# A change to a kernel

A Trainium2 kernel in raw Bass. Each change is traced through the code before it is run; then its result is given, and at the end why.

## The inputs

From the reference program:

~~~python
kernel_name = 'mk_macaron_d1_jaxref_r8_ea4a94'
~~~

The reference program's inputs, by name, type and shape:

~~~text
L0_attn_x: float32 [4, 1024, 128]
L0_attn_w_down_q: float32 [64, 128]
L0_attn_w_down_kv: float32 [64, 128]
L0_attn_w_up_q: float32 [1024, 64]
L0_attn_w_up_k: float32 [1024, 64]
L0_attn_w_up_v: float32 [1024, 64]
L0_attn_w_out: float32 [128, 1024]
L0_attn_ln_scale: float32 [128]
L0_attn_ln_bias: float32 [128]
L0_ffn_Wg: float32 [8, 128, 128]
L0_ffn_Wu: float32 [8, 128, 128]
L0_ffn_Wd: float32 [8, 128, 128]
L0_ffn_Wr: float32 [128, 8]
L0_ffn_temperature: float32 [1]
~~~

## The kernel

This version passes the check below. Parts that the changes do not touch are left out, as marked.

~~~python
from contextlib import ExitStack
import numpy as np
import concourse.bass as bass
from concourse import mybir
F32 = mybir.dt.float32
F16 = mybir.dt.float16
ALU = mybir.AluOpType
ACT = mybir.ActivationFunctionType
AX = mybir.AxisListType
B, S, D = 4, 1024, 128
H, DH = 16, 64
E, I = 8, 128
P = 128
T = B * S
NT = T // P
NQ = T // 512
# ... lines 17 to 22 stand in the diff
Z_LOW = float(np.log(ZONE_LOW / (1.0 - ZONE_LOW)))
MAX_SCALE = 64.0
def rope_tables():
    inv_freq = 1.0 / 10000.0 ** (np.arange(0, DH, 2, dtype=np.float32) / DH)
# ... lines 27 to 39 stand in the diff
        def sb(name, shape, dt=F32):
            return ctx.enter_context(nc.sbuf_tensor(name, shape, dt))
        def sem(name):
            return ctx.enter_context(nc.semaphore(name))
        ps = ctx.enter_context(nc.psum_tensor("ps", [P, 8, 512], F32))
        xg = sb("xg", [P, B + 2, TB, D])
# ... lines 46 to 52 stand in the diff
        w_ffn = {n: (sb(n + "_hi", [P, E, P], F16), sb(n + "_lo", [P, E, P], F16)) for n in ("wg", "wu", "wd")}
        wr_hi, wr_lo = sb("wr_hi", [P, E], F16), sb("wr_lo", [P, E], F16)
        rtemp = sb("rtemp", [P, 1])
        rev = sb("rev", [P, E])
        GT = (B + 2) * TB
        stat6 = sb("stat6", [P, 2, TB, 6])
        mean, var, m_sum, m_dif, v_sum = (sb(n, [P, 2, TB]) for n in ("mean", "var", "mean_sum", "mean_dif", "var_sum"))
        tanh_bias = sb("tanh_bias", [P, 2])
        rs0, rs1, root_tmp, rstd, nmr, rstd2, rr, nmrr, rstd_1 = (
            sb(n, [P, GT]) for n in ("var_eps", "minus_half_var", "root_tmp", "rstd", "minus_mean_rstd", "rstd2", "rstd_both",
                                     "minus_mean_both", "rstd_plus_1"))
        cq_t, ckv_t = xt_hi, xt_lo
        CV = 2 * DH + 1
# ... lines 66 to 76 stand in the diff
            words = n if dt is F32 else n // 2
            a = area[:, area_at[0]:area_at[0] + words]
            area_at[0] += words
            assert area_at[0] <= big, area_at
            return a if dt is F32 else a.bitcast(dt)
# ... lines 82 to 88 stand in the diff
        st_r = carve(E)
        staging_end = area_at[0]
        s_x = [sem(f"x_loaded_{n}") for n in range(B)]
        s_w = [sem(n + "_loaded") for n in ("wr", "wg", "wu", "wd")]
        s_up, s_small, s_rope = sem("up_w_loaded"), sem("small_loaded"), sem("rope_loaded")
        s_id, s_idz, s_c0 = sem("ident_ready"), sem("ident_zeroed"), sem("consts_ready")
        s_hi, s_lo, s_wc = sem("w_hi_done"), sem("w_lo_done"), sem("wc_product")
        s_wch, s_wcr = sem("wc_hi_done"), sem("wc_read")
        s_uph, s_upl, s_dnh, s_dnl = sem("up_hi_done"), sem("up_lo_done"), sem("down_hi_done"), sem("down_lo_done")
        s_rt = sem("rtemp_done")
        x_v = x.rearrange("(n p) d -> p n d", p=P)
        split = [(st_r, wr_hi[:], wr_lo[:])] + [(st[n], *(t[:].rearrange("p e i -> p (e i)") for t in w_ffn[n]))
                                                for n in ("wg", "wu", "wd")]
        def load_sync(sp):
            def load_x(c):
                sp.dma_start(xs[:, 8 * c:8 * c + 8, :], x_v[:, 8 * c:8 * c + 8, :]).then_inc(s_x[c], 16)
            load_x(0)
            sp.dma_start(st_r, wr).then_inc(s_w[0], 16)
            sp.dma_start(st["wg"].rearrange("p (e i) -> p e i", e=E), wg.rearrange("e d i -> d e i")).then_inc(s_w[1], 16)
            sp.dma_start(st["wu"].rearrange("p (e i) -> p e i", e=E), wu.rearrange("e d i -> d e i")).then_inc(s_w[2], 16)
            load_x(1)
            sp.dma_start(st["wd"].rearrange("p (e i) -> p e i", e=E), wd.rearrange("e i d -> i e d")).then_inc(s_w[3], 16)
            load_x(2)
            load_x(3)
            sp.dma_start(st_up, wup_in).then_inc(s_up, 16)
            sp.dma_start(cs[:], rope).then_inc(s_rope, 16)
        def load_scalar(act):
            act.dma_start(st_v.rearrange("p (j r) -> p j r", j=PAIRS), wuv.rearrange("(j p) r -> p j r", p=P)).then_inc(s_small, 16)
            act.dma_start(st_o.rearrange("p (j d) -> p j d", j=PAIRS), wo.rearrange("(j p) d -> p j d", p=P)).then_inc(s_small, 16)
# ... lines 118 to 122 left out
        def high_halves(act):
            for n, (src, hi, _) in enumerate(split):
                act.wait_ge(s_w[n], 16)
                nc.scalar.copy(hi, src).then_inc(s_hi, 1)
        def low_halves(pool):
            for n, (src, hi, lo) in enumerate(split):
                pool.wait_ge(s_w[n], 16)
                pool.wait_ge(s_hi, n + 1)
                nc.gpsimd.tensor_tensor(lo, src, hi, ALU.subtract).then_inc(s_lo, 1)
# ... lines 132 to 143 stand in the diff
            nc.vector.memset(tanh_bias[:, 0:1], (0.5 - CENTER) * 0.5 / 0.1).then_inc(s_c0, 1)
            nc.vector.memset(tanh_bias[:, 1:2], (0.5 - CENTER) * 0.5 / 0.3).then_inc(s_c0, 1)
            for e in range(E):
                nc.vector.memset(rev[:, e:e + 1], float(E - e)).then_inc(s_c0, 1)
            nc.vector.memset(xg[:, 0], 0.0).then_inc(s_c0, 1)
            nc.vector.memset(xg[:, B + 1], 0.0).then_inc(s_c0, 1)
            nc.vector.memset(mm[:], 0.0).then_inc(s_mmz, 1)
        def latent_out_product(pe):
            pe.wait_ge(s_small, 112)
            for hh in range(2):
                rows = slice(64 * hh, 64 * hh + 64)
# ... lines 155 to 159 left out
        wc_parts = [(slice(64 * hh, 64 * hh + 64), slice(4 * g, 4 * g + 4), 2 * hh + g) for hh in range(2) for g in range(2)]
        def latent_out_high(act):
            act.wait_ge(s_wc, 1)
            for rows, js, bank in wc_parts:
                nc.scalar.copy(wc_hi[rows, js, :], ps[rows, bank, :].rearrange("p (j d) -> p j d", d=D)).then_inc(s_wch, 1)
        def latent_out_low(v):
            for n, (rows, js, bank) in enumerate(wc_parts):
                v.wait_ge(s_wch, n + 1)
                nc.vector.tensor_tensor(wc_lo[rows, js, :], ps[rows, bank, :].rearrange("p (j d) -> p j d", d=D),
                                        wc_hi[rows, js, :], ALU.subtract).then_inc(s_wcr, 1)
        def up_high(act, w):
# ... lines 171 to 179 stand in the diff
        def down_low(v, n):
            k, r = n // 2, n % 2
            v.wait_ge(s_dnh, n + 1)
            nc.vector.tensor_tensor(wd2[:, k, 1, 64 * r:64 * r + 64], st_dn[:, 64 * k:64 * k + 64],
                                    wd2[:, k, 0, 64 * r:64 * r + 64], ALU.subtract).then_inc(s_dnl, 1)
        def inverse_root(link, v_eps, minus_half, root, tmp):
            i32 = mybir.dt.int32
            link(lambda: nc.vector.tensor_scalar(root.bitcast(i32), v_eps.bitcast(i32), -0.5, float(0x5F3759DF), ALU.mult, ALU.add))
            link(lambda: nc.vector.tensor_scalar(minus_half, v_eps, -0.5, None, ALU.mult))
            for _ in range(3):
                link(lambda: nc.vector.tensor_tensor(tmp, root, root, ALU.mult))
# ... lines 191 to 193 left out
        def chain(v, s, p, count):
            at = [0]
            def link(make, back=1):
                done = p * count + (at[0] + 1 - back)
                if done > 0:
                    v.wait_ge(s, done)
# ... lines 200 to 202 left out
        def norm(v, g, s_chain, s_done, twice=False):
# ... lines 204 to 208 left out
            kind = 1 if twice else 0
            m_, var_, ms, md, vs = (t[:, kind, :] for t in (mean, var, m_sum, m_dif, v_sum))
            m_e, v_e_, m_o, v_o_ = (stat6[:, kind, :, c] for c in (1, 2, 4, 5))
            def stats(n):
                xj = xg[:, bass.ds(g, 1), n, :].rearrange("p b d -> p (b d)")
                at[0] += 1
                nc.vector.bn_stats(stat6[:, kind, n, :], xj).then_inc(s_chain, 1)
# ... lines 216 to 231 left out
            def last():
# ... lines 233 to 236 left out
                nc.vector.scalar_tensor_tensor(nm, m_, -1.0, rt, ALU.mult, ALU.mult).then_inc(s_done, 1)
# ... lines 238 to 241 left out
        qk = {n: carve(4 * S, F16).rearrange("p (u h n) -> p u h n", u=2, h=2) for n in ("Q1", "K1")}
# ... lines 243 to 246 left out
        s_qz = sem("qk_zeroed")
        def clear(v, n):
            if n > 8:
                v.wait_ge(s_qz, 8)
                nc.vector.memset(qk["K2"][64:65, (n - 9) // 2, (n - 9) % 2, :], -MAX_SCALE).then_inc(s_qz, 1)
                return
            if n < 8:
                t_ = qk[("Q2", "K2")[n // 4]][:, (n // 2) % 2, n % 2, :]
            else:
                t_ = cx
            nc.vector.memset(t_, 0.0).then_inc(s_qz, 1)
        area_at[0] = here
        p32_even = carve(2 * 1024).rearrange("p (s n) -> p s n", s=2)
# ... lines 260 to 270 stand in the diff
        mt = carve(2 * P, F16).rearrange("p (a n) -> p a n", a=2)
        rsum = carve(4)
        mm = sb("max_columns", [P, 2, P])
        s_mf, s_mr = sem("misc_filled"), sem("misc_read")
        s_rc, s_rh, s_rl = sem("rotated_sum"), sem("rotated_hi"), sem("rotated_lo")
        s_sq, s_sk = sem("q_stacked"), sem("k_stacked")
        s_mm, s_mmz, s_mrow = sem("max_columns_done"), sem("max_columns_zeroed"), sem("max_row_stored")
        s_s, s_e32, s_e16, s_ea = sem("scores"), sem("exp_f32"), sem("exp_hi"), sem("exp_f32_in_place")
        s_pd, s_pp = sem("p_lo_dve"), sem("p_lo_pool")
        s_pv, s_rs, s_cx = sem("pv"), sem("row_sums_inverted"), sem("context")
        s_oh = sem("context_T_hi")
        def ffn(name):
# ... lines 283 to 287 left out
            h_hi = carve(2 * 512, F16).rearrange("p (s n) -> p s n", s=2)
            h_lo = carve(2 * 512, F16).rearrange("p (s n) -> p s n", s=2)
            wt = carve(2 * 512, F16).rearrange("p (s n) -> p s n", s=2)
            z, th, w, fb, t0, t1, oh, fbm = (
# ... lines 292 to 298 left out
            first = name == "f1"
            s_ch, s_rstd = sem(name + "_norm_chain"), sem(name + "_rstd")
            s_xn, s_xT, s_xhi, s_xlo = (sem(name + n) for n in ("_xn", "_xT", "_xT_hi", "_xT_lo"))
            s_z, s_zr, s_th, s_tt, s_ex = (sem(name + n) for n in ("_logits", "_logits_read", "_tanh", "_tanh_dist", "_abs_tanh"))
            s_rc, s_routed = sem(name + "_route_chain"), sem(name + "_route_done")
            s_wr, s_wt, s_wz = sem(name + "_w_rows"), sem(name + "_w_rows_stored"), sem(name + "_w_rows_zeroed")
            s_g, s_u, s_wb = (sem(name + n) for n in ("_gate", "_up", "_wbcast"))
            s_si, s_gu, s_hw = sem(name + "_silu"), sem(name + "_gate_up"), sem(name + "_h")
            s_hh, s_hl, s_dn = sem(name + "_h_hi"), sem(name + "_h_lo"), sem(name + "_down")
            s_y0, s_y = sem(name + "_y_zeroed"), sem(name + "_y_added")
# ... lines 309 to 313 left out
            with nc.Block() as block:
                @block.sync
                def _(sp):
                    if first:
                        load_sync(sp)
                        sp.wait_ge(s_rope, 16)
                    else:
                        o_v = out.rearrange("(n p) d -> p n d", p=P)
                        for b_ in range(B):
                            for a in range(2):
                                if b_ < B - 1 and a == 0:
                                    continue
                                sp.wait_ge(s_y, 2 * b_ + (3 if a else 2))
                                n0 = TB * b_ + (4 * a if b_ == B - 1 else 0)
                                n1 = TB * b_ + 4 * (a + 1)
                                sp.dma_start(o_v[:, n0:n1, :], xs[:, n0:n1, :]).then_inc(s_out, 16)
                        sp.wait_ge(s_out, (B + 1) * 16)
                @block.tensor
                def _(pe):
                    def transpose(p, a):
                        pe.wait_ge(s_xn, 2 * p + (a + 1))
                        if a == 1:
                            pe.wait_ge(s_xlo, 2 * p + 1)
                        elif p > 0:
                            pe.wait_ge(s_y, 2 * p - 1)
                        for j in range(4):
                            last = nc.tensor.transpose(ps[:, 7, P * j:P * j + P], xn[:, a, j, :], ident[:])
                        last.then_inc(s_xT, 1)
                    def router(p):
                        pe.wait_ge(s_xlo, 2 * p + 2)
                        for j in range(TB):
                            cols = bass.ds(p * S + P * j, P)
# ... lines 346 to 361 left out
                    def gate_up(i, t, k):
                        e, b = k % E, k % 2
                        cols = bass.ds(t * S + 512 * (k // E), 512)
                        for w_h, w_l, bank, read, done in ((g_hi, g_lo, 0, s_si, s_g), (u_hi, u_lo, 2, s_gu, s_u)):
                            if not (t == 0 and k < 2):
                                pe.wait_ge(read, i - 1 if read is s_si else i)
# ... lines 368 to 370 left out
                            nc.tensor.matmul(o, w_l[:, e, :], xt_hi[:, cols], start=False, stop=True).then_inc(done, 1)
# ... lines 372 to 378 left out
                    def down(i, t, k, last_turn):
# ... lines 380 to 389 left out
                        for j in range(4):
                            o = ps[:, 6 + k // E, P * j:P * j + P]
                            cols = slice(P * j, P * j + P)
# ... lines 393 to 398 left out
                    def turn(t, last):
                        for k in range(16):
# ... lines 401 to 410 left out
                            if not last and k in (13, 14):
                                weight_rows(t + 1, k - 13)
                            if ahead:
# ... lines 414 to 420 stand in the diff
                        pe.wait_ge(s_lo, 1)
                    router(0)
                    if first:
# ... lines 424 to 435 left out
                def _(act):
# ... lines 437 to 446 left out
                    def hi(p, a):
                        act.wait_ge(s_xT, 2 * p + (a + 1))
                        nc.scalar.copy(xt_hi[:, bass.ds(p * S + 512 * a, 512)], ps[:, 7, :]).then_inc(s_xhi, 1)
# ... lines 450 to 460 left out
                    def rows(p, a):
                        act.wait_ge(s_wr, 2 * p + (a + 1))
                        nc.scalar.copy(wt[0:2 * E, a, :], ps[0:2 * E, 6, :]).then_inc(s_wt, 1)
# ... lines 464 to 468 left out
                    def turn(t, last):
                        for k in range(16):
# ... lines 471 to 475 left out
                            nc.scalar.copy(h_hi[:, k % 2, :], hw[:, k % 2, :]).then_inc(s_hh, 1)
# ... lines 477 to 506 left out
                    rows(0, 0)
                    rows(0, 1)
                    turns(turn)
                @block.gpsimd
                def _(pool):
                    def turn(t, last):
                        for k in range(16):
                            i = t * 16 + k
                            pool.wait_ge(s_hh, i + 1)
# ... lines 516 to 523 stand in the diff
                    if first:
                        low_halves(pool)
                    pool.sem_inc(s_hl, 2)
                    turns(turn)
                @block.vector
                def _(v):
                    def lo(p, a):
                        v.wait_ge(s_xhi, 2 * p + (a + 1))
                        cols = bass.ds(p * S + 512 * a, 512)
                        nc.vector.tensor_tensor(xt_lo[:, cols], ps[:, 7, :], xt_hi[:, cols], ALU.subtract).then_inc(s_xlo, 1)
                    def logits(p):
                        v.wait_ge(s_z, p + 1)
                        nc.vector.tensor_scalar(z, ps[:, 7, 0:TB * E].rearrange("p (t e) -> p t e", e=E), rtemp[:, 0:1],
                                                None, ALU.mult).then_inc(s_zr, 1)
# ... lines 538 to 541 left out
                    def route(p):
# ... lines 543 to 579 left out
                        def low_half():
                            assert at[0] == ROUTE_LINKS, at
                            v.wait_ge(s_rc, p * ROUTE_LINKS + ROUTE_LINKS)
                            tt(whl[:, :, 1, :], w, whl[:, :, 0, :], ALU.subtract).then_inc(s_routed, 1)
                        return parts + [low_half]
                    def add_y(t, a):
# ... lines 586 to 588 left out
                        nc.vector.scalar_tensor_tensor(xq, y_, 0.5, xq, ALU.mult, ALU.add).then_inc(s_y, 1)
                    def turn(t, last):
# ... lines 591 to 624 left out
                        for k in range(16):
# ... lines 626 to 628 left out
                            nc.vector.tensor_tensor(gu[:, b, :], gate[:, b, :], ps[:, 2 + b, :], ALU.mult).then_inc(s_gu, 1)
# ... lines 630 to 634 left out
                            nc.vector.tensor_tensor(hw[:, b, :], gu[:, b, :], ps[:, 4 + b, :], ALU.mult).then_inc(s_hw, 1)
# ... lines 636 to 671 left out
        s_out = sem("out_written")
        s_an, s_ann = sem("attention_norm_chain"), sem("attention_norms")
# ... lines 674 to 680 left out
        s_yr, s_yn, s_yT = sem("y_residual"), sem("yn_done"), sem("yT_done")
        s_h32, s_hhi, s_hlo = sem("h32_done"), sem("hT_hi"), sem("hT_lo")
        s_lat, s_lhi, s_llo = sem("latents_product"), sem("latents_hi"), sem("latents_lo")
        with nc.Block() as block:
            @block.vector
            def _(v):
# ... lines 687 to 691 left out
                for q in range(NQ + 1):
                    some_norm(3)
                    if q < NQ:
# ... lines 695 to 697 left out
                        nc.vector.tensor_scalar(h32[:, q % 2, :], ps[:, q % 2, :], lnsb[:, 0:1], lnsb[:, 1:2],
                                                ALU.mult, ALU.add).then_inc(s_h32, 1)
                        some_norm(3)
                        v.wait_ge(s_yn, q + 1)
                        for n in range(4 * q, 4 * q + 4):
                            nc.vector.tensor_scalar(xs[:, n, :], xs[:, n, :], rstd_1[:, TB + n:TB + n + 1], nmr[:, TB + n:TB + n + 1],
                                                    ALU.mult, ALU.add).then_inc(s_yr, 1)
                            some_norm(1)
                    if q >= 1:
                        p, cols, bank = q - 1, slice(512 * q - 512, 512 * q), 2 + 3 * ((q - 1) % 2)
                        for k, dst in enumerate((cq_t, ckv_t)):
                            v.wait_ge(s_lhi, 3 * p + k + 1)
                            nc.vector.tensor_tensor(dst[64:128, cols], ps[64:128, bank + k, :], dst[64:128, cols],
                                                    ALU.subtract).then_inc(s_llo, 1)
                        v.wait_ge(s_lhi, 3 * p + 3)
                        cvt = cv_all[:, 4 * p:4 * p + 4, :]
                        nc.vector.tensor_tensor(cvt[:, :, DH + 1:CV], ps[:, bank + 2, 0:256].rearrange("p (t r) -> p t r", r=DH),
                                                cvt[:, :, 0:DH], ALU.subtract).then_inc(s_llo, 1)
            @block.gpsimd
            def _(pool):
                for q in range(NQ):
# ... lines 719 to 722 left out
                    nc.gpsimd.tensor_tensor(hh_lo[:, q % 2, :], h32[:, q % 2, :], hh_hi[:, q % 2, :],
                                            ALU.subtract).then_inc(s_hlo, 1)
            @block.scalar
            def _(act):
# ... lines 727 to 736 left out
                def latents(q):
                    cols, bank = slice(512 * q, 512 * q + 512), 2 + 3 * (q % 2)
                    for k, dst in enumerate((cq_t, ckv_t)):
                        act.wait_ge(s_lat, 3 * q + k + 1)
                        nc.scalar.copy(dst[:, cols], ps[:, bank + k, :]).then_inc(s_lhi, 1)
                    act.wait_ge(s_lat, 3 * q + 3)
                    nc.scalar.copy(cv_all[:, 4 * q:4 * q + 4, 0:DH],
                                   ps[:, bank + 2, 0:256].rearrange("p (t r) -> p t r", r=DH)).then_inc(s_lhi, 1)
                normed(0)
                for q in range(NQ):
# ... lines 747 to 751 left out
                    nc.scalar.copy(hh_hi[:, q % 2, :], h32[:, q % 2, :]).then_inc(s_hhi, 1)
# ... lines 753 to 756 left out
            def _(pe):
# ... lines 758 to 765 left out
                for q in range(NQ):
                    if q + 1 < NQ:
                        transposes(q + 1)
                    bank = 2 + 3 * (q % 2)
# ... lines 770 to 773 left out
                    for k in range(2):
                        for m, (w_, a_) in enumerate(((0, a_hi), (0, a_lo), (1, a_hi))):
                            last = nc.tensor.matmul(ps[:, bank + k, :], wd2[:, k, w_, :], a_, start=(m == 0), stop=(m == 2))
                        last.then_inc(s_lat, 1)
                    for j in range(4):
                        cols = slice(P * j, P * j + P)
                        for m, (a_, w_) in enumerate(((a_hi, 0), (a_hi, 1), (a_lo, 0))):
# ... lines 781 to 805 stand in the diff
            for u in range(UNITS):
                left = UNITS - 1 - u
                unit(u, u % 2, left, n, n % 2)
                n += sum(len(items(s, left)) for s in range(STEPS))
            return n
        with nc.Block() as block:
            @block.tensor
            def _(pe):
                def misc(item, u, k, n, par, ot_read=None):
                    kind, off, hd, i = item
                    w, slot = u + off, (k + off) % 2
                    bank = ps[:, 6 + par, :]
# ... lines 818 to 839 stand in the diff
                            last = nc.tensor.transpose(bank[:, P * t:P * t + P], cx[:, 4 * i + t, :], ident[:])
                    else:
                        pe.wait_ge(s_oh, u * 2 + (i + 1))
                        pe.wait_ge(s_mr, ot_read[i])
                        for t in range(4):
                            a = [c_[:, 4 * i + t, :] for c_ in (cxt_hi, cxt_lo)]
                            for m, (x_, y_) in enumerate(((0, 0), (0, 1), (1, 0))):
                                last = nc.tensor.matmul(bank[:, P * t:P * t + P], a[x_], (wc_hi, wc_lo)[y_][:, w % PAIRS, :],
                                                        start=(t == 0 and m == 0), stop=(m == 2), skip_group_check=True)
                    last.then_inc(s_mf, 1)
                def scores(u, k, s, kk):
                    hd, qh, kt = s // 8, (s // 4) % 2, 2 * (s % 4) + kk
                    if s % 8 == 0 and kk == 0:
                        pe.wait_ge(s_mrow, (u * 2 + (hd + 2)) * 16)
                    o = ps[:, 2 * (s % 2) + kk, :]
                    keys, qs = slice(P * kt, P * kt + P), slice(512 * qh, 512 * qh + 512)
                    nc.tensor.matmul(o, qk["K1"][:, k, hd, keys], qk["Q1"][:, k, hd, qs], start=True, stop=False)
                    return nc.tensor.matmul(o, qk["K2"][:, k, hd, keys], qk["Q2"][:, k, hd, qs], start=False, stop=True)
                def pv(u, k, s, kk):
# ... lines 859 to 867 left out
                    for j in range(4):
                        c = 512 * kk + P * j
                        o = ps[:, 4 + (s // 4) % 2, (DH + 1) * j:(DH + 1) * (j + 1)]
                        first = kt == 0 and j == 0
                        nc.tensor.matmul(o, p_hi[:, s % 4, c:c + P], latents[:, 0:DH + 1], start=first, stop=False,
                                         skip_group_check=True)
                        nc.tensor.matmul(o[:, 0:DH], p_hi[:, s % 4, c:c + P], latents[:, DH + 1:CV], start=False,
                                         stop=False, skip_group_check=True)
                        last = nc.tensor.matmul(o, p_lo[:, s % 4, c:c + P], latents[:, 0:DH + 1], start=False,
                                                stop=(kt == 7), skip_group_check=True)
                    return last
# ... lines 879 to 887 stand in the diff
                        g = u * STEPS + s
                        work = []
                        if s + 2 < STEPS or left >= 1:
                            t, v_, k_ = ((s + 2), u, k) if s + 2 < STEPS else (s + 2 - STEPS, u + 1, 1 - k)
# ... lines 892 to 894 left out
                            def even_half0(t=t, v_=v_, k_=k_):
                                both_read()
                                scores(v_, k_, t, 0)
                            def even_half1(t=t, v_=v_, k_=k_):
                                scores(v_, k_, t, 1).then_inc(s_s, 1)
# ... lines 900 to 902 left out
                            def odd_half0(t=t, v_=v_, k_=k_, g=g):
                                pe.wait_ge(s_pd, (g + 1) // 2)
                                scores(v_, k_, t, 0).then_inc(s_s, 1)
# ... lines 906 to 919 left out
                pv(UNITS - 1, (UNITS - 1) % 2, STEPS - 1, 0)
                pv(UNITS - 1, (UNITS - 1) % 2, STEPS - 1, 1).then_inc(s_pv, 1)
                for m, item in enumerate(after):
                    misc(item, UNITS, 0, n + m, (n + m) % 2, [n + 1, n + 2])
            @block.vector
            def _(v):
                def misc(item, u, k, n, par):
                    kind, off, hd, i = item
                    w = u + off
# ... lines 929 to 939 stand in the diff
                        if i == 15:
                            v.wait_ge(s_mr, n + 1)
                            nc.vector.tensor_reduce(mm[:, hd, 0:8], mx[:, hd].rearrange("p k q -> p q k"), AX.X,
                                                    ALU.max).then_inc(s_mm, 1)
# ... lines 944 to 950 stand in the diff
                        nc.vector.tensor_copy(cxt_hi[:, c_, :], both).then_inc(s_oh, 1)
                        v.wait_ge(s_oh, u * 2 + (i + 1))
                        nc.vector.tensor_tensor(cxt_lo[:, c_, :], both, cxt_hi[:, c_, :], ALU.subtract).then_inc(s_mr, 1)
                    else:
                        grp = (u + (off + PAIRS)) // PAIRS
                        xo = xg[:, bass.ds(grp, 1), 4 * i:4 * i + 4, :].rearrange("p b t d -> p (b t) d")
                        nc.vector.tensor_tensor(xo, xo, bank.rearrange("p (t d) -> p t d", d=D), ALU.add).then_inc(s_mr, 1)
                def low(g, s):
                    v.wait_ge(s_ea, (g + 1) // 2)
                    v.wait_ge(s_e16, g + 1)
                    nc.vector.tensor_tensor(p_lo[:, s % 4, 0:512], ps[:, 2, :], p_hi[:, s % 4, 0:512],
                                            ALU.subtract).then_inc(s_pd, 1)
                def prologue():
                    v.sem_inc(s_cx, 2)
                    for n, item in enumerate(before):
                        misc(item, 0, 0, n, n % 2)
# ... lines 967 to 973 stand in the diff
                    v.wait_ge(s_pv, u * STEPS + (4 * grp + 4))
                    v.wait_ge(s_cx, u * 4 + (grp + 2))
                    nc.vector.reciprocal(rsum, o[:, :, DH]).then_inc(s_rs, 1)
                    v.wait_ge(s_rs, u * 4 + (grp + 1))
                    nc.vector.tensor_tensor(cx[:, 4 * qh:4 * qh + 4, DH * hd:DH * hd + DH], o[:, :, 0:DH],
                                            rsum.unsqueeze(2).broadcast_to([P, 4, DH]), ALU.mult).then_inc(s_cx, 1)
                def unit(u, k, left, n, par):
                    for s in range(STEPS):
                        todo = items(s, left)
# ... lines 983 to 996 left out
            def _(act):
                def exps(g, s):
                    act.wait_ge(s_s, g + 1)
# ... lines 1000 to 1003 left out
                    if s % 2 == 0:
                        nc.scalar.activation(p32_even[:, (s // 2) % 2, :], sc, ACT.Exp, scale=0.125).then_inc(s_e32, 1)
                    else:
# ... lines 1007 to 1028 stand in the diff
                def low(g, s):
                    pool.wait_ge(s_e32, g + 1)
                    pool.wait_ge(s_e16, g + 1)
# ... lines 1032 to 1076 stand in the diff
                def prologue():
                    sp.sem_inc(s_mrow, 16)
                    stack(0, 0)
                    stack(1, 1)
                    max_row(0, 0, read_before[("M", 0, 0, 0)])
                def unit(u, k, left, n, par):
                    sp.wait_ge(s_mr, n)
                    max_row(k, 1, n + read_by(("M", 0, 1, 0), left))
                    if left >= 1:
                        max_row(1 - k, 0, n + read_by(("M", 1, 0, 0), left))
                    if left >= 2:
                        sp.wait_ge(s_s, (u + 1) * STEPS)
# ... lines 1089 to 1112 left out
~~~

## The check

Each version is built for the chip and then run in the instruction-level simulator with its race detector on. The run must end, and the outputs must be finite and agree with the reference within bounds. A version can fail by a data race, a semaphore race, a deadlock, NaN or inf, wrong values, a read of memory that it has not written, or a refusal by the build. The simulator fills memory that was never written with NaN and refuses most reads of bytes that still belong to an earlier tile.

## Change 1, to the kernel above

~~~diff
--- before.py
+++ after.py
@@ -17,6 +17,8 @@
 TB = S // P
 PAIRS = H // 2
 UNITS = B * PAIRS
+GROUPS = UNITS // 2
+HALF = H * DH // 2
 EPS = 1e-5
 ZONE_LOW = float(0.5 - np.log(4.0 / 3.0))
 CENTER = float(1.0 / np.e)
@@ -27,13 +29,9 @@
     freqs = np.outer(np.arange(S, dtype=np.float32), inv_freq)
     cos = np.concatenate([np.cos(freqs), np.cos(freqs)], -1)[:, ::2]
     sin = np.concatenate([np.sin(freqs), np.sin(freqs)], -1)[:, ::2]
-    sign = np.where(np.arange(DH) % 2 == 0, -1.0, 1.0)[:, None]
-    c = np.repeat(cos.T, 2, axis=0)
-    s = np.repeat(sin.T, 2, axis=0) * sign
-    return np.stack([np.tile(c, (2, 1)), np.tile(s, (2, 1))], 1).astype(np.float32)
+    return np.stack([np.tile(cos.T[:DH // 2], (4, 1)), np.tile(sin.T[:DH // 2], (4, 1))], 1).astype(np.float32)
 def up_columns(wq, wk):
-    swap = np.arange(H * DH) ^ 1
-    four = np.stack([w[:, i] for w in (np.transpose(wq), np.transpose(wk)) for i in (np.arange(H * DH), swap)], 1)
+    four = np.stack([np.transpose(w)[:, i::2] for w in (wq, wk) for i in range(2)], 1)
     return np.concatenate([four, four], 0)
 def build(nc, x, wg, wu, wd, wr, temp, wdq, wdkv, wup_in, wuv, wo, lns, lnb, rope, out):
     with ExitStack() as ctx:
@@ -46,7 +44,6 @@
         xs = xg[:, 1:B + 1].rearrange("p b t d -> p (b t) d")
         ident = sb("ident", [P, P])
         ident16 = sb("ident16", [P, P], F16)
-        ident_64th = sb("ident_64th", [P, P])
         rows_sum = sb("rows_sum", [P, E], F16)
         xt_hi = sb("xt_hi", [P, T], F16)
         xt_lo = sb("xt_lo", [P, T], F16)
@@ -66,11 +63,11 @@
         cv_all = sb("cv_all", [P, NT, CV], F16)
         wc_hi = sb("wc_hi", [P, PAIRS, D], F16)
         wc_lo = sb("wc_lo", [P, PAIRS, D], F16)
-        wup = sb("wup", [P, 4, 2, H * DH], F16)
+        wup = sb("wup", [P, 4, 2, HALF], F16)
         wd2 = sb("wd2", [P, 2, 3, P], F16)
         lnsb = sb("lnsb", [P, 2])
         cs = sb("cs", [P, 2, S])
-        big = 26 * 1024
+        big = 30 * 1024
         area = sb("area", [P, big])
         area_at = [0]
         def carve(n, dt=F32):
@@ -82,7 +79,7 @@
         FFN_WORDS = 9 * 1024
         area_at[0] = FFN_WORDS
         st = {n: carve(E * P) for n in ("wg", "wu", "wd")}
-        st_up = carve(4 * H * DH).rearrange("p (w n) -> p w n", w=4)
+        st_up = carve(4 * HALF).rearrange("p (w n) -> p w n", w=4)
         st_v = carve(PAIRS * DH)
         st_o = carve(PAIRS * D)
         st_dn = carve(2 * P)
@@ -132,12 +129,11 @@
         def identities(pool):
             nc.gpsimd.memset(ident[:], 0.0).then_inc(s_idz, 1)
             nc.gpsimd.memset(ident16[:], 0.0).then_inc(s_idz, 1)
-            nc.gpsimd.memset(ident_64th[:], 0.0).then_inc(s_idz, 1)
-            pool.wait_ge(s_idz, 3)
-            for m, value in ((ident, 1.0), (ident16, 1.0), (ident_64th, 1.0 / MAX_SCALE)):
-                nc.gpsimd.affine_select(out=m[:], in_=m[:], compare_op=ALU.not_equal, fill=value, base=0,
+            pool.wait_ge(s_idz, 2)
+            for m in (ident, ident16):
+                nc.gpsimd.affine_select(out=m[:], in_=m[:], compare_op=ALU.not_equal, fill=1.0, base=0,
                                         pattern=[[-1, P]], channel_multiplier=1).then_inc(s_id, 1)
-            pool.wait_ge(s_id, 3)
+            pool.wait_ge(s_id, 2)
             nc.gpsimd.tensor_tensor(rows_sum[:], ident16[:, 0:E], ident16[:, E:2 * E], ALU.add).then_inc(s_id, 1)
             nc.gpsimd.memset(cv_all[:, :, DH:DH + 1], 1.0).then_inc(s_c0, 1)
         def constants(v):
@@ -171,9 +167,8 @@
             act.wait_ge(s_up, 16)
             nc.scalar.copy(wup[:, w, 0, :], st_up[:, w, :]).then_inc(s_uph, 1)
         def up_low(pool, n):
-            w, cols = n // 2, slice(512 * (n % 2), 512 * (n % 2) + 512)
-            pool.wait_ge(s_uph, w + 1)
-            nc.gpsimd.tensor_tensor(wup[:, w, 1, cols], st_up[:, w, cols], wup[:, w, 0, cols], ALU.subtract).then_inc(s_upl, 1)
+            pool.wait_ge(s_uph, n + 1)
+            nc.gpsimd.tensor_tensor(wup[:, n, 1, :], st_up[:, n, :], wup[:, n, 0, :], ALU.subtract).then_inc(s_upl, 1)
         def down_high(act, n):
             k, r = n // 2, n % 2
             nc.scalar.copy(wd2[:, k, 0, 64 * r:64 * r + 64], st_dn[:, 64 * k:64 * k + 64]).then_inc(s_dnh, 1)
@@ -260,11 +255,11 @@
         p32_odd = carve(2 * 512).rearrange("p (s n) -> p s n", s=2)
         p_hi = carve(4 * 1024, F16).rearrange("p (s n) -> p s n", s=4)
         p_lo = carve(4 * 1024, F16).rearrange("p (s n) -> p s n", s=4)
-        ra = carve(2 * 512).rearrange("p (s n) -> p s n", s=2)
-        rb = carve(2 * 512).rearrange("p (s n) -> p s n", s=2)
-        rc = carve(2 * 512).rearrange("p (s n) -> p s n", s=2)
-        r_hi = carve(4 * 512, F16).rearrange("p (c n) -> p c n", c=4)
-        r_lo = carve(4 * 512, F16).rearrange("p (c n) -> p c n", c=4)
+        ra = carve(4 * 512).rearrange("p (s c n) -> p s c n", s=2, c=2)
+        rb = carve(4 * 512).rearrange("p (s c n) -> p s c n", s=2, c=2)
+        rc = carve(4 * 512).rearrange("p (s c n) -> p s c n", s=2, c=2)
+        r_hi = carve(12 * 512, F16).rearrange("p (b h c n) -> p b h c n", b=3, h=2, c=2)
+        r_lo = carve(12 * 512, F16).rearrange("p (b h c n) -> p b h c n", b=3, h=2, c=2)
         cxt_hi = carve(S, F16).rearrange("p (t n) -> p t n", t=TB)
         cxt_lo = carve(S, F16).rearrange("p (t n) -> p t n", t=TB)
         mx = carve(2 * 16).rearrange("p (a k q) -> p a k q", a=2, k=2)
@@ -414,7 +409,7 @@
                                 weight(i + 2, t2, k2)
                     pe.sem_inc(s_dn, 2)
                     if first:
-                        pe.wait_ge(s_id, 4)
+                        pe.wait_ge(s_id, 3)
                     transpose(0, 0)
                     transpose(0, 1)
                     if first:
@@ -516,8 +511,8 @@
                             pool.wait_ge(s_dn, i + 1)
                             nc.gpsimd.tensor_tensor(h_lo[:, k % 2, :], hw[:, k % 2, :], h_hi[:, k % 2, :],
                                                     ALU.subtract).then_inc(s_hl, 1)
-                            if first and last and 3 <= k < 11:
-                                up_low(pool, k - 3)
+                            if first and last and k in (3, 5, 7, 9):
+                                up_low(pool, k // 2 - 1)
                     if first:
                         identities(pool)
                     nc.gpsimd.memset(wt, 0.0).then_inc(s_wz, 1)
@@ -781,25 +776,36 @@
                             last = nc.tensor.matmul(ps[:, bank + 2, DH * j:DH * j + DH], a_[:, cols], wd2[:, 1, w_, 0:DH],
                                                     start=(j == 0 and m == 0), stop=(m == 2), skip_group_check=True)
                     last.then_inc(s_lat, 1)
-        ROT_SUM, ROT_HI, ROT_LO = (5, 7, 11, 13), (6, 8, 12, 14), (7, 9, 13, 15)
+        SUMS, CASTS, LOWS = {1: (6, 0), 3: (6, 1), 9: (7, 0), 11: (7, 1)}, {4: 6, 12: 7}, {5: (6, 0), 7: (6, 1), 13: (7, 0), 15: (7, 1)}
+        CHUNKS = 4 * GROUPS
         STEPS = 16
         def tiles(kind, off, hd, *span):
             return [(kind, off, hd, i) for i in range(*span)]
-        letters = {"a": tiles("A", 0, 1, 10, 16), "b": tiles("A", 1, 0, 16), "c": tiles("A", 1, 1, 10), "r": tiles("R", 2, 0, 8),
+        letters = {"a": tiles("A", 0, 1, 10, 16), "b": tiles("A", 1, 0, 16), "c": tiles("A", 1, 1, 10),
+                   "r": [("R", n, 0, i) for n in (7, 8) for i in range(2)],
                    "T": tiles("OT", -1, 0, 2), "P": tiles("OP", -1, 0, 2), "m": tiles("M", 0, 1, 1), "n": tiles("M", 1, 0, 1)}
         plan = {s: [letters[c].pop(0) for c in step] for s, step in enumerate(
-            "aa aaa aT Tmrb rb Prbb rbb Pbbb bb rbbb rbb rccn rc ccc cc cc".split())}
+            "aa aaaa Tm Tbb Pb Pbbb rb rbb bb bbbb bcn ccc c ccc rc rc".split())}
         assert not any(letters.values())
-        letters = {"r": tiles("R", 0, 0, 8), "s": tiles("R", 1, 0, 8), "a": tiles("A", 0, 0, 16), "m": tiles("M", 0, 0, 1),
+        letters = {"r": [("R", n, 0, i) for n in range(7) for i in range(2)], "a": tiles("A", 0, 0, 16), "m": tiles("M", 0, 0, 1),
                    "b": tiles("A", 0, 1, 10)}
-        before = [letters[c].pop(0) for c in "rrrrrrrrssssaaaaaassaaaaaassaaaambbbbbbbbbb"]
+        before = [letters[c].pop(0) for c in "rrrrrrrrrraaaaaarraaaaaarraaaambbbbbbbbbb"]
         assert not any(letters.values())
         read_before = {item: n + 1 for n, item in enumerate(before)}
         after = [("OT", -1, 0, 0), ("OT", -1, 0, 1), ("OP", -1, 0, 0), ("OP", -1, 0, 1)]
         def items(s, left):
-            return [i for i in plan[s] if i[1] <= left]
+            u = UNITS - 1 - left
+            return [i for i in plan[s] if (2 * u + i[1] < CHUNKS if i[0] == "R" else i[1] <= left)]
         def read_by(item, left):
             return [i for s in range(STEPS) for i in items(s, left)].index(item) + 1
+        def buffer_of(c):
+            return ((c // 4) % 2, 2)[(c // 2) % 2], c % 2
+        def rotation_read(c):
+            if c < 7:
+                return read_before[("R", c, 0, 1)]
+            u = (c - 7) // 2
+            n = len(before) + sum(len(items(s, UNITS - 1 - v)) for v in range(u) for s in range(STEPS))
+            return n + read_by(("R", c - 2 * u, 0, 1), UNITS - 1 - u)
         def run_units(prologue, unit):
             prologue()
             n = len(before)
@@ -818,22 +824,23 @@
                     if n >= 2:
                         pe.wait_ge(s_mr, n - 1)
                     if kind == "R":
-                        c, half_, sw = i // 2, (i // 2) % 2, i % 2
-                        which = 2 * (c // 2) + sw
-                        j0, t0 = P * (w % PAIRS), S * (w // PAIRS) + 512 * half_
-                        src = (cq_t, ckv_t)[c // 2][:, t0:t0 + 512]
+                        c = 2 * u + off
+                        kind_, half_ = (c // 2) % 2, c % 2
+                        which = 2 * kind_ + i
+                        j0, t0 = P * ((c // 4) % 4), S * (c // 16) + 512 * half_
+                        src = (cq_t, ckv_t)[kind_][:, t0:t0 + 512]
                         nc.tensor.matmul(bank, wup[:, which, 0, j0:j0 + P], src, start=True, stop=False)
                         last = nc.tensor.matmul(bank, wup[:, which, 1, j0:j0 + P], src, start=False, stop=True)
                     elif kind == "A":
                         if i == 0 and hd == 0:
-                            pe.wait_ge(s_sq, (w + 1) * 96)
-                            pe.wait_ge(s_sk, (w + 1) * 96)
+                            pe.wait_ge(s_sq, (w + 1) * 192)
+                            pe.wait_ge(s_sk, (w + 1) * 192)
                         qt, kh = i // 2, i % 2
                         last = nc.tensor.matmul(bank, qk["Q1"][:, slot, hd, P * qt:P * qt + P],
                                                 qk["K1"][:, slot, hd, 512 * kh:512 * kh + 512], start=True, stop=True)
                     elif kind == "M":
                         pe.wait_ge(s_mm, w * 2 + (hd + 1))
-                        last = nc.tensor.matmul(bank[:, 0:P], mm[:, hd, :], ident_64th[:], start=True, stop=True)
+                        last = nc.tensor.transpose(bank[:, 0:P], mm[:, hd, :], ident[:])
                     elif kind == "OT":
                         pe.wait_ge(s_cx, u * 4 + 2)
                         for t in range(4):
@@ -879,9 +886,10 @@
                 def prologue():
                     for n, item in enumerate(before):
                         misc(item, 0, 0, n, n % 2)
-                    for s in range(2):
-                        scores(0, 0, s, 0)
-                        scores(0, 0, s, 1).then_inc(s_s, 1)
+                        if n == len(before) - 6:
+                            for s in range(2):
+                                scores(0, 0, s, 0)
+                                scores(0, 0, s, 1).then_inc(s_s, 1)
                 def unit(u, k, left, n, par):
                     ot_read = [n + read_by(("OT", -1, 0, i), left) for i in range(2)]
                     for s in range(STEPS):
@@ -929,11 +937,12 @@
                     bank = ps[:, 6 + par, :]
                     v.wait_ge(s_mf, n + 1)
                     if kind == "R":
-                        c, half_, sw = i // 2, (i // 2) % 2, i % 2
-                        if not (w == 0 and c < 2):
-                            v.wait_ge(s_rc, w * 4 + (c - 1))
-                        nc.vector.tensor_tensor((ra, rb)[sw][:, c % 2, :], bank, cs[:, sw, 512 * half_:512 * half_ + 512],
-                                                ALU.mult).then_inc(s_mr, 1)
+                        c = 2 * u + off
+                        cos, sin = (cs[:, t, 512 * (c % 2):512 * (c % 2) + 512] for t in range(2))
+                        if c >= 2:
+                            v.wait_ge(s_rc, 2 * (c - 1))
+                        nc.vector.tensor_tensor(ra[:, c % 2, i, :], bank, cos, ALU.mult)
+                        nc.vector.tensor_tensor(rb[:, c % 2, 1 - i, :], bank, sin, ALU.mult).then_inc(s_mr, 1)
                     elif kind == "A":
                         qt, kh = i // 2, i % 2
                         nc.vector.tensor_reduce(mx[:, hd, kh, qt:qt + 1], bank, AX.X, ALU.max).then_inc(s_mr, 1)
@@ -944,7 +953,7 @@
                     elif kind == "M":
                         if w > 0:
                             v.wait_ge(s_mrow, (w * 2 + hd) * 16)
-                        nc.vector.tensor_copy(mt[0:8, hd, :], bank[0:8, 0:P]).then_inc(s_mr, 1)
+                        nc.vector.tensor_scalar(mt[0:8, hd, :], bank[0:8, 0:P], 1.0 / MAX_SCALE, None, ALU.mult).then_inc(s_mr, 1)
                     elif kind == "OT":
                         c_ = slice(4 * i, 4 * i + 4)
                         both = bank.rearrange("p (t n) -> p t n", t=4)
@@ -967,7 +976,8 @@
                         if n % 2 == 1 and 3 <= n < 11:
                             c = (n - 3) // 2
                             v.wait_ge(s_rh, c + 1)
-                            nc.vector.tensor_tensor(r_lo[:, c, :], rc[:, c % 2, :], r_hi[:, c, :], ALU.subtract).then_inc(s_rl, 1)
+                            b_, h_ = buffer_of(c)
+                            nc.vector.tensor_tensor(r_lo[:, b_, h_], rc[:, c % 2], r_hi[:, b_, h_], ALU.subtract).then_inc(s_rl, 2)
                 def context(u, grp):
                     hd, qh = grp // 2, grp % 2
                     o = ps[:, 4 + grp % 2, 0:4 * (DH + 1)].rearrange("p (t r) -> p t r", r=DH + 1)
@@ -1007,22 +1017,25 @@
                         nc.scalar.activation(p32_odd[:, (s // 2) % 2, :], ps[:, 3, :], ACT.Exp, scale=0.125).then_inc(s_e32, 1)
                         act.wait_ge(s_e16, g + 1)
                         nc.scalar.activation(ps[:, 2, :], ps[:, 2, :], ACT.Exp, scale=0.125).then_inc(s_ea, 1)
-                def rot_hi(w, c):
-                    act.wait_ge(s_rc, w * 4 + (c + 1))
-                    if w > 0:
-                        act.wait_ge((s_sq, s_sk)[c // 2], w * 96)
-                    nc.scalar.copy(r_hi[:, c, :], rc[:, c % 2, :]).then_inc(s_rh, 1)
+                def rot_hi(c):
+                    act.wait_ge(s_rc, 2 * (c + 1))
+                    group, kind = c // 4, (c // 2) % 2
+                    if kind == 0 and group >= 2:
+                        act.wait_ge(s_sq, (2 * group - 2) * 192)
+                    if kind == 1 and group >= 1:
+                        act.wait_ge(s_sk, (2 * group) * 192)
+                    b_, h_ = buffer_of(c)
+                    nc.scalar.copy(r_hi[:, b_, h_], rc[:, c % 2]).then_inc(s_rh, 1)
                 def prologue():
-                    for w in range(2):
-                        for c in range(4):
-                            rot_hi(w, c)
+                    for c in range(6):
+                        rot_hi(c)
                     exps(0, 0)
                 def unit(u, k, left, n, par):
                     for s in range(STEPS):
                         if s + 1 < STEPS or left >= 1:
                             exps(u * STEPS + (s + 1), (s + 1) % STEPS)
-                        if left >= 2 and s in ROT_HI:
-                            rot_hi(u + 2, ROT_HI.index(s))
+                        if s in CASTS and 2 * u + CASTS[s] < CHUNKS:
+                            rot_hi(2 * u + CASTS[s])
                 run_units(prologue, unit)
             @block.gpsimd
             def _(pool):
@@ -1032,45 +1045,53 @@
                     c0, src = (512, p32_odd) if s % 2 else (0, p32_even)
                     nc.gpsimd.tensor_tensor(p_lo[:, s % 4, c0:], src[:, (s // 2) % 2, :], p_hi[:, s % 4, c0:],
                                             ALU.subtract).then_inc(s_pp, 1)
-                def rot_sum(w, c, read):
-                    pool.wait_ge(s_mr, read)
-                    if not (w == 0 and c < 2):
-                        pool.wait_ge(s_rl, 4 if w == 1 and c == 0 else w * 4 + (c - 1))
-                    nc.gpsimd.tensor_tensor(rc[:, c % 2, :], ra[:, c % 2, :], rb[:, c % 2, :], ALU.add).then_inc(s_rc, 1)
-                def rot_lo(w, c):
-                    pool.wait_ge(s_rh, w * 4 + (c + 1))
-                    nc.gpsimd.tensor_tensor(r_lo[:, c, :], rc[:, c % 2, :], r_hi[:, c, :], ALU.subtract).then_inc(s_rl, 1)
+                def rot_sum(c, i):
+                    pool.wait_ge(s_mr, rotation_read(c))
+                    if c >= 2:
+                        pool.wait_ge(s_rl, 2 * (c - 1))
+                    nc.gpsimd.tensor_tensor(rc[:, c % 2, i, :], ra[:, c % 2, i, :], rb[:, c % 2, i, :],
+                                            (ALU.subtract, ALU.add)[i]).then_inc(s_rc, 1)
+                def rot_lo(c, i):
+                    pool.wait_ge(s_rh, c + 1)
+                    if c == 4:
+                        pool.wait_ge(s_rl, 2 * c)
+                    b_, h_ = buffer_of(c)
+                    nc.gpsimd.tensor_tensor(r_lo[:, b_, h_, i, :], rc[:, c % 2, i, :], r_hi[:, b_, h_, i, :],
+                                            ALU.subtract).then_inc(s_rl, 1)
                 def prologue():
-                    for w in range(2):
-                        for c in range(4):
-                            rot_sum(w, c, read_before[("R", w, 0, 2 * c + 1)])
-                            if w == 1:
-                                rot_lo(w, c)
+                    for c in range(6):
+                        for i in range(2):
+                            rot_sum(c, i)
+                        if c >= 4:
+                            for i in range(2):
+                                rot_lo(c, i)
                 def unit(u, k, left, n, par):
                     for s in range(STEPS):
                         low(u * STEPS + s, s)
-                        if left >= 2:
-                            if s in ROT_LO:
-                                rot_lo(u + 2, ROT_LO.index(s))
-                            if s in ROT_SUM:
-                                c = ROT_SUM.index(s)
-                                rot_sum(u + 2, c, n + read_by(("R", 2, 0, 2 * c + 1), left))
+                        for table, work in ((SUMS, rot_sum), (LOWS, rot_lo)):
+                            if s in table and 2 * u + table[s][0] < CHUNKS:
+                                work(2 * u + table[s][0], table[s][1])
                 run_units(prologue, unit)
             @block.sync
             def _(sp):
                 def stack(w, slot):
-                    for kind, done in ((0, s_sq), (2, s_sk)):
-                        for sm in (s_rh, s_rl):
-                            sp.wait_ge(sm, w * 4 + (kind + 2))
+                    group = w // 2
+                    for kind, done in ((0, s_sq), (1, s_sk)):
+                        sp.wait_ge(s_rh, 4 * group + 2 * kind + 2)
+                        sp.wait_ge(s_rl, 2 * (4 * group + 2 * kind + 2))
                         for hd in range(2):
-                            rows = slice(64 * hd, 64 * hd + 64)
-                            hi, lo = (t[rows, kind:kind + 2, :].rearrange("p c n -> p (c n)") for t in (r_hi, r_lo))
-                            if kind == 0:
-                                moves = (("Q1", 0, hi), ("Q1", 64, lo), ("Q2", 0, hi))
-                            else:
-                                moves = (("K1", 0, hi), ("K1", 64, hi), ("K2", 0, lo))
-                            for name_, row, src in moves:
-                                sp.dma_start(qk[name_][row:row + 64, slot, hd, :], src).then_inc(done, 16)
+                            head = 2 * (w % 2) + hd
+                            for i in range(2):
+                                b_ = buffer_of(4 * group + 2 * kind)[0]
+                                hi, lo = (t[32 * head:32 * head + 32, b_, :, i, :] for t in (r_hi, r_lo))
+                                if kind == 0:
+                                    moves = (("Q1", 0, hi), ("Q1", 64, lo), ("Q2", 0, hi))
+                                else:
+                                    moves = (("K1", 0, hi), ("K1", 64, hi), ("K2", 0, lo))
+                                for name_, row, src in moves:
+                                    row += 32 * i
+                                    sp.dma_start(qk[name_][row:row + 32, slot, hd, :].rearrange("p (h n) -> p h n", h=2),
+                                                 src).then_inc(done, 16)
                 def max_row(slot, hd, read):
                     sp.wait_ge(s_mr, read)
                     sp.dma_start(qk["Q2"][64:65, slot, hd, :], mt[0:8, hd, :]).then_inc(s_mrow, 16)
~~~

### Trace

1. The hunks, in order.
- `GROUPS`, `HALF` are new constants: 16 and 512.
- `rope_tables`, `up_columns`: even and odd columns are separated, and the tables have 32 rows tiled four times.
- `ident_64th` is removed.
- `wup` and `st_up` are halved, and `big` goes from 26 to 30 K words.
- `identities`: `s_idz` goes to 2, `s_id` to 2 and then 3.
- `up_low`: four calls instead of eight.
- `ra`, `rb`, `rc` gain an even/odd axis; `r_hi`, `r_lo` get three buffers.
- New plan, `items`, `buffer_of` and `rotation_read`.
- PE `misc`: R indexing, `s_sq`/`s_sk` thresholds of 192 per w, and M becomes a transpose. Prologue scores move earlier.
- Vector: R makes two products with one increment; M scales; prologue lows add 2 to `s_rl`.
- Scalar `rot_hi` uses chunks with new waits. Pool `rot_sum`/`rot_lo` are split by i.
- SP `stack` issues 32-row DMAs, 12 per kind.

2. Identities. Two memsets give `s_idz` = 2. Two selects and `rows_sum` give `s_id` = 3, and PE waits for 3. M now multiplies by `1.0 / MAX_SCALE` after the transpose, so the value written to `mt` is the old one. `ident` is ready long before. Closed.

3. `up_low` runs at k = 3, 5, 7, 9 with n = k // 2 - 1 = 0, 1, 2, 3. Each covers all 512 columns of one w after `s_uph` n + 1. All four are covered.

4. Space, in bytes per partition for the printed tensors:
- `xg` 24576, identities 768, `rows_sum` 16, `xt` pair 16384, `w_ffn` 12288;
- router, `rev`, `rtemp` 68, statistics and bias 712, nine roots 1728;
- `cv_all` 8256, `wc` pair 4096, `wup` 8192, `wd2` 1536, `lnsb` 8, `cs` 8192, `area` 122880, `mm` 1024.

The total is 210724 against about 208 KiB, so the printed part fits. Inside `area`, the carves after `here` shown in the diff and next to it sum to 2048+1024+2048+2048+6144+6144+1024+32+128+4 = 20644 words. Q1, K1, Q2, K2 and `cx` need about 9216 more, giving 29860 of 30720. The value of `here` is in left-out lines.

5. Plan counts. Steps hold a = 6, b = 16, c = 10, r = 4, plus T, T, P, P, m, n: 42 items. `before` holds 14 r, 16 a, 1 m, 10 b: 41. Both match their letters. Chunk c = 2u + off with off 7 or 8; u = 0 gives 7 and 8, u = 10 gives 27 and 28, u = 28 gives 63 and drops 64. `rotation_read(27)` uses u = 10 and off 7, which matches.

6. Rotation arithmetic. Item i = 0 (even columns) writes `ra[.., 0]` = e·cos and `rb[.., 1]` = e·sin. Item i = 1 writes `ra[.., 1]` = o·cos and `rb[.., 0]` = o·sin. `rot_sum` gives e·cos - o·sin and o·cos + e·sin. Columns `j0` take four heads of 32, and c // 16 is the batch. The values are right.

7. The first product has no increment. Does the increment on `rb` cover `ra`? Vector's queue is strict FIFO, and the Trainium skill's VectorE page says the next op does not start until the pipe empties, with the warning that this is no visibility fence for a following read. Here the dependent reader is Pool, behind the second product's completion. The two products touch disjoint outputs. This leaves a small doubt.

8. Slot reuse of `ra`, `rc`. Vector chunk c waits `s_rc` 2(c - 1), so both sums of c - 2 are done. Pool `rot_sum` waits `s_rl` 2(c - 1), so both lows of c - 2 are done. In the prologue, after n = 3, 5, 7, 9 vector adds 2 each, reaching 8. Pool's `rot_lo(4)` waits 8 before adding, so the two writers do not mix. Trip n = 5: low(1) needs `s_rh` 2, needs `s_rc` 4, needs `s_mr` 4, already met. Trip n = 9: low(3) needs `s_rc` 8, needs `s_mr` 8 and `s_rl` 4. No cycle.

9. In units, chunk 2u+7 is read at steps 6 and 7, summed at 9 and 11, cast at 12, lowered at 13 and 15. Chunk 2u+8 is read at 14 and 15 and summed at steps 1 and 3 of the next unit. The order holds.

10. Early scores at n = 35 need `s_mrow` 32, which needs the read of M at n = 30; PE has already issued that. They use banks 0 to 3, misc uses 6 and 7. No cycle.

11. `r_hi` reuse. Each kind of each `stack` gives 2·2·3 = 12 DMAs, 192. Chunk 6 (kind 1, group 1) waits `s_sk` 384, both stacks of group 0. Chunk 8 (kind 0, group 2) waits `s_sq` 384. Both name the right stacks.

12. Can a threshold on `s_sq` be met by another stack's increments? In the steady state, w = u + 1 waits for (u + 2)·192 at step 3 on PE. SP reaches its unit-end work only after `sp.wait_ge(s_s, (u + 1) * STEPS)`, which PE satisfies after that wait. The stack call after it is in left-out lines; if it follows there, it cannot contribute early.

13. The prologue is different. SP runs `stack(0, 0)` then `stack(1, 1)`. Both have group = 0. Stack 0 waits `s_rh` 2 and `s_rl` 4, issues 12 DMAs on `s_sq`, waits `s_rh` 4 and `s_rl` 8, then issues 12 on `s_sk`. Stack 1 repeats the same four waits, all already met, and issues 12 more on `s_sq` and 12 more on `s_sk`. Nothing waits for `s_sq` or `s_sk` between them.

14. PE's first A item (n = 10) does `pe.wait_ge(s_sq, (w + 1) * 192)` with w = 0, so 192. Up to 24 DMAs, 384 counts, can be in flight. The Trainium skill's DMA page says completion is not FIFO per issuing engine, and that two DMAs in flight on one semaphore let a later one's increments fill the earlier one's count. So 192 can be met while part of stack 0 is missing, and the matmul reads `Q1` slot 0.

15. Did another wait close this before? The removed lines `if w > 0: act.wait_ge((s_sq, s_sk)[c // 2], w * 96)` held the casts for w = 1 until stack 0 had landed, and old `stack(1, 1)` waited for those casts. With two units sharing one group there is no cast between the stacks. In the new code the first wait on these semaphores in Scalar is 384 for chunk 6, after both stacks. The question stays open and is the fault. `s_sk` at 192 has the same shape.

16. Weighing. Arithmetic, indices, slots and space hold in the printed lines. The certain structural defect is the PE wait for 192, which increments of stack 0 and stack 1 can meet alike. The unordered read of `qk` slot 0 is its consequence, so the semaphore race should be reported first. The remaining chance of passing rests on how the detector orders DMAs of one queue.

Verdict before the run: it fails with a semaphore race (chance of passing: 17 in 100).

### Result

The version failed with a semaphore race.

~~~text
SemaphoreRace: SP (I-34749) increments semaphore 130:q_stacked from 192 to 208 and is not ordered after PE (I-4510)'s wait for it >= 192, which can be met by SP (I-34721) (incremented it to 16), SP (I-34722) (incremented it to 32), SP (I-34723) (incremented it to 48), SP (I-34724) (incremented it to 64), SP (I-34725) (incremented it to 80), SP (I-34726) (incremented it to 96), SP (I-34727) (incremented it to 112), SP (I-34728) (incremented it to 128), SP (I-34729) (incremented it to 144), SP (I-34730) (incremented it to 160), SP (I-34731) (incremented it to 176), SP (I-34732) (incremented it to 192) and also by SP (I-34722) (incremented it to 32), SP (I-34723) (incremented it to 48), SP (I-34724) (incremented it to 64), SP (I-34725) (incremented it to 80), SP (I-34726) (incremented it to 96), SP (I-34727) (incremented it to 112), SP (I-34728) (incremented it to 128), SP (I-34729) (increm
~~~

## Trying a fix

Steps 13 to 15 found this fault. I-4510 is PE's `s_sq` wait for 192 of step 14; I-34721 to I-34732 are `stack(0, 0)`'s twelve DMAs, and I-34749 is the first one of `stack(1, 1)`. The printed message breaks off. `s_sk` has the same slip.

~~~diff
--- before.py
+++ after.py
@@ -1080,4 +1080,6 @@
                         sp.wait_ge(s_rh, 4 * group + 2 * kind + 2)
                         sp.wait_ge(s_rl, 2 * (4 * group + 2 * kind + 2))
+                        if w > 0:
+                            sp.wait_ge(done, w * 192)
                         for hd in range(2):
                             head = 2 * (w % 2) + hd
~~~

SP now issues no DMA of `stack(w, ...)` on `s_sq` or `s_sk` until the earlier stacks' `w * 192` has landed, so later increments are ordered after those that PE's and Scalar's waits counted. The wait needs only DMAs already issued, so it adds no cycle, and it takes no space. What remains is a later fault that the stop in the prologue hid, in the units' slot reuse or the chunk schedule; the printed counts speak against one. Chance of passing: 80 in 100.

The patched version passed the check.

The run confirms that the added `sp.wait_ge(done, w * 192)` closes the race; the patched version was not run on a chip. It cures the fault and keeps the change. It gives up the overlap of stack 1's DMAs with the landing of stack 0's DMAs on the same semaphore, though the two fill different slots. That the wait adds no cycle in the units rests on left-out calls of `stack`, and the passing run bears it out.

## Why change 1 failed

The rule comes from the message and the Trainium skill's DMA page: on a shared semaphore, increments of a later DMA must not be able to fill the count of earlier DMAs that a wait names. An uncounted increment is safe when it is ordered after the wait, or after the increments that the wait counted. Before the change, the Scalar wait that step 15 quotes gave that order.

A chip could be harmed too (not run): completion is not FIFO per issuing engine, so PE could read incomplete `Q1` or `K1`.

The trace in hindsight. The verdict before the run was right. Steps 13 to 15 decided it, and they hold.

Step 4 left `here` open and took the sizes of `Q2`, `K2` and `cx` from unseen lines; the simulated runs show that the build accepted the space. Step 12 rested on the left-out `stack` call. In the patched version the wait inside `stack` orders the increments wherever that call stands, as long as the stacks are issued in order of `w`.

Step 7's doubt, the `ra` product without its own increment, is unchanged in the patched version. The simulator accepts it, which settles nothing for a chip.

To carry over. When a change lets two DMA batches share one readiness condition, check whether some removed wait used to hold the second batch until the first had landed. If nothing in the new code orders the second batch's increments after the first batch's, or after the wait, a wait for the first batch's count on a semaphore shared by both is ambiguous.
